# A change to a kernel

A Trainium2 kernel in raw Bass. Each change is traced through the code before it is run; then its result is given, and at the end why.

## The kernel

This version passes the check below. Parts that the changes do not touch are left out, as marked.

~~~python
import concourse.bass as bass
from concourse import mybir
from contextlib import ExitStack
def build(nc, x, pairs, weight_rows, edges, tails, mats_dram, rows_dram, bias_rows, cols, w_edge, out, N, E, F, FE):
    mats = list(mats_dram)
    fp32, bf16, fp16, i32 = mybir.dt.float32, mybir.dt.bfloat16, mybir.dt.float16, mybir.dt.int32
    ALU, ACT, AX = mybir.AluOpType, mybir.ActivationFunctionType, mybir.AxisListType
    P, U = 128, 8
    GE = P * U
    NG = -(-E // GE)
    NG += -NG % 4
    NT = NG * U
    FT, RT = E // P, E % P
# ... lines 14 to 19 left out
    NP = NB * P
# ... lines 21 to 30 left out
    BW = VW * WN
# ... lines 32 to 41 left out
    WBLK, WFIRST = 20, 40
# ... lines 43 to 47 left out
    with ctx:
# ... lines 49 to 52 left out
        def sem(name):
            return ctx.enter_context(nc.semaphore(name))
        table = nc.dram_tensor("table", (NP, F), fp32, kind="Internal").ap()
        qtable = nc.dram_tensor("qtable", (AW, 3 * F), bf16, kind="Internal").ap()
# ... lines 57 to 63 stand in the diff
        parts_dram = nc.dram_tensor("parts_dram", (NP, 3 * F), bf16, kind="Internal").ap()
# ... lines 65 to 67 left out
        TAB = sb("TAB", [P, NB, F])
        aggX = sb("aggX", [F + 1, AW])
        aggT = aggX[0:F, :]
# ... lines 71 to 77 stand in the diff
        w6 = sb("w6", [KE, UH, F], bf16)
# ... lines 79 to 81 left out
        identb = sb("identb", [P, P], bf16)
# ... lines 83 to 109 left out
        msq = sb("msq", [F, 1])
# ... lines 111 to 131 left out
        EA_END = NG * 2 * KE * 2
# ... lines 133 to 145 left out
        assert 2 * CB * F * 4 + CB * P * 4 + CB * F * 2 <= first.at - key_at - (NT - GT) * 2 - 32
        l_rows_sb = first(3 * F, bf16)
        R1 = first(F)
        tt3 = [late(CB * F).rearrange("p (b f) -> p b f", f=F) for i in range(2)]
# ... lines 150 to 161 stand in the diff
        wadj = third(NB * PB).rearrange("p (b n) -> p b n", n=PB)
        assert third.at >= EA_END
        ew_all = third(NT).rearrange("p (g u) -> p g u", u=U)
        wrows = [third(U * F).rearrange("p (u f) -> p u f", f=F) for i in range(4)]
# ... lines 166 to 176 stand in the diff
            assert fourth[0] <= NB * F
            return TAB[:, :, :].rearrange("p b f -> p (b f)")[:, fourth[0] - n:fourth[0]]
        wkey, wslo, wslo_h, wwin = in_tab(NTW), in_tab(NTW), in_tab(NTW // 2).bitcast(fp16), in_tab(NVW * NVT)
        wgat = in_tab(NWG * U)
# ... lines 181 to 187 stand in the diff
        wsrchot = [gathot[i // 4][:, :, :].rearrange("p u n -> p (u n)").bitcast(fp32)[:, (i % 4) * P:(i % 4 + 1) * P] for i in range(WKEYS)]
        wruns = work[3][:, 0:NVW * P]
        tail = spare[:, NB * F:NP]
# ... lines 191 to 199 left out
        ps01 = pb("ps01", [P, 8, P])
        ps23 = pb("ps23", [P, 8, P])
        ps45 = pb("ps45", [P, 8, P])
        ps67 = pb("ps67", [P, 8, P])
        ps6 = ps67[:, 0:4, :].rearrange("p b n -> p (b n)")
        ps7 = ps67[:, 4:8, :].rearrange("p b n -> p (b n)")
# ... lines 206 to 214 left out
        class Chain:
# ... lines 216 to 221 left out
            def done(self):
                assert self.n == self.length, (self.n, self.length)
        loop_gate = sem("loop_gate")
        s_pad, s_dst, s_src, s_ea, s_w, s_const = sem("s_pad"), sem("s_dst"), sem("s_src"), sem("s_ea"), sem("s_w"), sem("s_const")
        s_sel, s_mask, s_pe, s_dve = sem("s_sel"), sem("s_mask"), sem("s_pe"), sem("s_dve")
# ... lines 227 to 234 stand in the diff
        run_a, run_b = scratch(NV * P), scratch(NV * P)
# ... lines 236 to 267 left out
        def turned_windows(ps, dest):
            front, back = ps
            return [(dest[:, 0:8 * NVT].rearrange("p (h w) -> p h w", h=2), front.rearrange("p (h b) n -> p h (b n)", h=2)[:, :, 0:4 * NVT]),
                    (dest[:, 8 * NVT:NW], flat(back)[:, 0:NW - 8 * NVT])]
        step = {}
# ... lines 273 to 286 stand in the diff
                    eng.wait_ge(s_sel, 6)
                    link(nc.vector.tensor_copy(w6[:, :, :], wf))
                    link(nc.vector.tensor_tensor(wm, wf, w6[:, :, :], ALU.subtract))
                    link(nc.vector.tensor_scalar(wpart, w6[:, :, :], rowsel[:, 0:1], None, ALU.mult))
                    link(nc.vector.tensor_copy(w6[:, :, :], wm))
                    link(nc.vector.tensor_tensor(wf, wm, w6[:, :, :], ALU.subtract))
                    link(nc.vector.scalar_tensor_tensor(out=wpart, in0=w6[:, :, :], scalar=rowsel[:, 1:2], in1=wpart, op0=ALU.mult, op1=ALU.add))
# ... lines 294 to 299 stand in the diff
                eng.wait_ge(s_first, 16)
# ... lines 301 to 305 left out
                eng.wait_ge(s_pad, 5)
# ... lines 307 to 403 left out
            @block.gpsimd
# ... lines 405 to 411 stand in the diff
                eng.memset(rowsel, 1.0).then_inc(s_const, 1)
# ... lines 413 to 433 left out
                def fetch_runs(h, after):
                    eng.wait_ge(s_dve, after)
                    eng.sem_inc(loop_gate, 1)
# ... lines 437 to 446 left out
            def _(eng):
                eng.dma_start(first_i, edges["dst"][0:1, :].to_broadcast([P, FT])).then_inc(s_first, 16)
# ... lines 449 to 456 stand in the diff
                    eng.dma_start(brow[0:1, i, :], rows_dram[name].rearrange("(a f) -> a f", a=1)).then_inc(s_bias, 16)
                eng.dma_start(X[:, 0:NB - 1, :], x[0:(NB - 1) * P, :].rearrange("(b p) f -> p b f", p=P)).then_inc(s_w, 16)
                eng.dma_start(X[0:N - (NB - 1) * P, NB - 1, :], x[(NB - 1) * P:N, :]).then_inc(s_w, 16)
                for i, name in enumerate(mats):
# ... lines 461 to 465 left out
                for c in range(PARTS):
                    for u in range(UH):
                        o = (c * UH + u) * FE
# ... lines 469 to 476 stand in the diff
                eng.wait_ge(s_dve, step["groups"])
                nc.tensor.transpose(ps01[0:NG, 0, :], gmin, ident[:, :])
                nc.tensor.transpose(ps01[0:NG, 4, :], gmax, ident[:, :]).then_inc(s_pe, 1)
# ... lines 480 to 502 left out
            def _(eng):
                eng.wait_ge(s_dve, step["first"])
                for v in range(NV):
                    if v:
                        eng.wait_ge(s_sign, v)
# ... lines 508 to 524 stand in the diff
        def passes(eng):
# ... lines 526 to 537 left out
        def start_phase(link, target):
# ... lines 539 to 541 left out
            link.eng.sem_inc(loop_gate, 1)
        def accumulate(eng, target, g, ps):
            at = eng.value_load(basek_i[0:1, bass.ds(g, 1)], min_val=0, max_val=NP)
# ... lines 545 to 554 left out
        stored, parts_out, chunk_free = sem("stored"), sem("parts_out"), sem("chunk_free")
# ... lines 556 to 562 stand in the diff
        l_rows = [sem(f"l_rows{r}") for r in range(1, ROUNDS)]
# ... lines 564 to 618 left out
        with nc.Block() as block:
            @block.sync
            def _(eng):
# ... lines 622 to 660 left out
                eng.dma_start(wkey, keys_dram[:, :]).then_inc(s_back, 16)
                eng.dma_start(wslo_h, slos_dram[:, :]).then_inc(s_back, 16)
                eng.dma_start(dst_w[:, 0:FT - WFIRST * U], edges["dst"][:, WFIRST * U:FT]).then_inc(s_back, 16)
                eng.dma_start(dst_w[0:RT, FT - WFIRST * U:FT + 1 - WFIRST * U], tails["dst"].rearrange("(p u) -> p u", u=1)).then_inc(s_back, 16)
# ... lines 665 to 672 stand in the diff
                eng.wait_ge(parts_out, 16 * NCH * (ROUNDS - 1))
            @block.gpsimd
            def _(eng):
# ... lines 676 to 679 left out
                def rem(n):
# ... lines 681 to 685 left out
                    nc.gpsimd.tensor_tensor(rem3[n % 2], rows_of(r)[:, b, :], Hs[:, b, 0:F], ALU.subtract).then_inc(rem_up, 1)
                def low(n):
# ... lines 688 to 690 left out
                    nc.gpsimd.tensor_tensor(Hs[:, b, 2 * F:3 * F], rem3[n % 2], Hs[:, b, F:2 * F], ALU.subtract).then_inc(parts_up, 1)
# ... lines 692 to 705 left out
                def stray_rows(r):
                    with eng.Fori(0, S) as i:
                        n = i + S * (r - 1)
                        eng.wait_ge(l_sum, n + S)
                        nc.gpsimd.tensor_copy(l_idx_sb[:, :], flat(idx_all[:, :, :])[:, bass.ds(i % NT, 1)]).then_inc(l_idx, 1)
                        eng.wait_ge(l_idx, n + 1)
                        eng.sem_inc(loop_gate, 1)
# ... lines 713 to 730 left out
                nc.gpsimd.memset(flat(ew_all)[:, FT:NT], 0.0).then_inc(zeroed, 1)
                eng.sem_inc(loop_gate, 1)
# ... lines 733 to 737 left out
            def _(eng):
                def count_row(c):
                    eng.wait_ge(counted, c + 1)
                    nc.scalar.activation(aggX[:, c * CW:(c + 1) * CW].rearrange("p (h n) -> p h n", h=2),
                                         row_ps[c % 3][0:F + 1, :, :].rearrange("p (h b) n -> p h (b n)", h=2)[:, :, 0:CW // 2],
                                         ACT.Copy).then_inc(deg_rows, 1)
                def evacuate(q):
# ... lines 745 to 750 left out
                    if 4 * j + 4 <= VW:
                        nc.scalar.activation(blk[g % 3][:, :, 4 * j * WN:(4 * j + 4) * WN].rearrange("p b (h d) -> p h b d", h=2), two,
                                             ACT.Copy).then_inc(evac, 1)
                    else:
                        nc.scalar.activation(blk[g % 3][:, :, 4 * j * WN:P], two[:, 0, :, 0:P - 4 * j * WN], ACT.Copy).then_inc(evac, 1)
                def hi(n):
# ... lines 757 to 764 left out
                    nc.scalar.activation(Hs[:, b, 0:F], rows_of(n // NCH + 1)[:, b, :], ACT.Copy).then_inc(hi_up, 1)
                def mid(n):
# ... lines 767 to 769 left out
                    nc.scalar.activation(Hs[:, b, F:2 * F], rem3[n % 2], ACT.Copy).then_inc(mid_up, 1)
                def turn(n):
                    c = n % NCH
                    eng.wait_ge(turn_up, n + 1)
                    nc.scalar.activation(aggT[:, c * CW:(c + 1) * CW], flat(turn_ps[0:F, 0:CB, :]), ACT.Copy).then_inc(turned, 1)
                def node_T(r, c):
# ... lines 776 to 778 left out
                    nc.scalar.activation(xT[0:F, :], flat(ps01[0:F, 0:CB, :]), ACT.Copy).then_inc(rb_x, 1)
# ... lines 780 to 789 left out
                for c in range(NCH):
# ... lines 791 to 797 stand in the diff
# ... lines 798 to 851 left out
            def _(eng):
                S = strays(eng)
                eng.sem_inc(l_acc, 1)
# ... lines 855 to 880 left out
                def into_nodes(n):
                    is_block, i = UNITS[n % NU]
                    if is_block:
                        at, wide = i * BW, BW
                    else:
                        at, wide = eng.value_load(gather_base[0:1, i:i + 1], min_val=0, max_val=NP), P
# ... lines 887 to 890 left out
                def stray_sums(r, n_next):
# ... lines 892 to 897 left out
                    with eng.Fori(0, S) as i:
# ... lines 899 to 903 left out
                        at = eng.value_load(basek_i[0:1, bass.ds(t // U, 1)], min_val=0, max_val=NP)
# ... lines 905 to 1079 left out
            def _(eng):
# ... lines 1081 to 1282 left out
            return GOT[r] + (k // NROW + 1) * (16 * U)
# ... lines 1284 to 1290 stand in the diff
        nd_sum, nd_read, nd_out = sem("nd_sum"), sem("nd_read"), sem("nd_out")
# ... lines 1292 to 1299 left out
        ttr = [work[1][:, 0:CB * F].rearrange("p (b f) -> p b f", f=F), work[3][:, 0:CB * F].rearrange("p (b f) -> p b f", f=F)]
# ... lines 1301 to 1307 stand in the diff
            bank = ((m + 1) * (PT // 2) + 3) % 4
            return flat((ps01, ps23)[bank // 2][0:F, bank % 2 * 4:bank % 2 * 4 + 4, :])[:, 0:PB]
        STEPS = PT + NB
        TOTAL = PAIRS * STEPS
        GROUP_AT = {(2 * k + 1) * TOTAL // (2 * NWG): k for k in range(NWG)}
        EDGE_AT = {(2 * e + 1) * TOTAL // (2 * NG): e for e in range(NG)}
# ... lines 1314 to 1323 left out
        def stddev(eng, tt3, s1, v1, root):
# ... lines 1325 to 1329 left out
            eng.sem_inc(loop_gate, 1)
# ... lines 1331 to 1338 left out
        with nc.Block() as block:
            @block.gpsimd
            def _(eng):
                S = strays(eng)
                with eng.Fori(0, S) as i:
                    n = i + S * (ROUNDS - 1)
                    eng.wait_ge(l_sum, n + S)
                    nc.gpsimd.tensor_copy(l_idx_sb[:, :], flat(idx_all[:, :, :])[:, bass.ds(i % NT, 1)]).then_inc(l_idx, 1)
                    eng.wait_ge(l_idx, n + 1)
                    eng.sem_inc(loop_gate, 1)
# ... lines 1349 to 1351 left out
                for k in range(NWG):
# ... lines 1353 to 1356 left out
                    eng.sem_inc(loop_gate, 1)
                    for u in range(U):
                        eng.indirect_dma_start(
                            out=wrows[k % NROW][:, u, :], out_offset=None, in_=table[:, :],
# ... lines 1361 to 1371 stand in the diff
                eng.wait_ge(p_tab, 16 * NCH)
            @block.scalar
            def _(eng):
                def new_rows(c):
# ... lines 1376 to 1378 left out
                    nc.scalar.activation(newT[c % 2][0:F, :], flat(ps45[0:F, 0:CB, :]), ACT.Copy).then_inc(p_xT, 1)
                def source_operands(c):
                    eng.wait_ge(p_pmm, c + 1)
                    nc.scalar.activation(TAB[:, c * CB:(c + 1) * CB, :], ps67[:, 0:CB, 0:F], ACT.Copy).then_inc(p_p, 1)
                def turned_rows(c):
# ... lines 1384 to 1386 left out
                    nc.scalar.activation(xT[0:F, :], flat(ps01[0:F, 0:CB, :]), ACT.Copy).then_inc(nd_xT, 1)
                def evacuate(q):
                    eng.wait_ge(built, BUILT0 + 2 * q + 2)
                    m, j = divmod(q, PT // 2)
# ... lines 1391 to 1401 stand in the diff
                        eng.wait_ge(est_done, e - 1)
                    if e:
                        eng.wait_ge(er_stat, e)
                    nc.scalar.activation(er_out[0:F, :], flat(er_banks[0:F, :, :]), ACT.Relu,
                                         bias=cvec("b_edge"), accum_out=erst[e % 2][:, 0:1]).then_inc(er_relu, 1)
                    eng.wait_ge(er_relu, e + 1)
# ... lines 1408 to 1423 stand in the diff
                    if 1 <= c <= NCH:
# ... lines 1425 to 1428 left out
            def _(eng):
                S = strays(eng)
                eng.wait_ge(s_back, 96)
# ... lines 1432 to 1460 left out
                def node_sums(c):
# ... lines 1462 to 1465 left out
                    eng.sem_inc(nd_evac, 1)
                    link(nc.vector.tensor_tensor(RB[:, cb, :], RB[:, cb, :], X[:, cb, :], ALU.add))
                    link.done()
                def stray_sums():
                    eng.sem_inc(loop_gate, 1)
                    with eng.Fori(0, S) as i:
                        n, t = i + S * ROUNDS, i % NT
                        link = Chain(eng, l_link, i * 5 + S * (4 * ROUNDS) + 3 * ROUNDS, 5)
                        eng.sem_inc(loop_gate, 1)
# ... lines 1475 to 1477 left out
                        at = eng.value_load(basek_i[0:1, bass.ds(t // U, 1)], min_val=0, max_val=NP)
                        eng.wait_ge(l_sum, n + 1)
                        eng.wait_ge(l_acc, n + 1)
                        nc.vector.tensor_tensor(aggT[:, bass.ds(at, P)], aggT[:, bass.ds(at, P)], sum_ps, ALU.add).then_inc(l_acc, 1)
# ... lines 1482 to 1486 left out
                def into_nodes(k, dense):
                    at = eng.value_load(group_base[0:1, WFIRST + k:WFIRST + k + 1], min_val=0, max_val=NP)
# ... lines 1489 to 1530 left out
                def first(c):
# ... lines 1532 to 1537 left out
                    eng.sem_inc(nd_read, 1)
                    ln_first(link, t, s1r[c % 2])
                    eng.sem_inc(nd_var, 1)
                    link.done()
                def second(c):
                    link = Chain(eng, nd_link, min(4 * c + 6, 4 * NCH - 1), 1)
                    ln_second(eng, link, lambda j: X[:, c * CB + j, :], ttr[c % 2], s1r[c % 2], v1r[c % 2], c).then_inc(nd_out, 1)
# ... lines 1545 to 1552 left out
            def _(eng):
                S = strays(eng)
                nc.tensor.matmul(ps45[:, 0, 0:F], ones_row[0:1, :], bias("L2b"), start=True, stop=True).then_inc(nd_bias, 1)
# ... lines 1556 to 1572 left out
                def stray_products():
                    eng.sem_inc(loop_gate, 1)
# ... lines 1575 to 1590 left out
                def apply(m, b):
                    if b == 0:
                        eng.wait_ge(evac, EVAC0 + (m + 1) * PT // 2)
# ... lines 1594 to 1612 stand in the diff
                    if k:
# ... lines 1614 to 1619 left out
                for c in range(NCH):
                    if c + 1 < NCH:
# ... lines 1622 to 1628 stand in the diff
                    t = built_at(s)
# ... lines 1630 to 1632 left out
                        apply(s // STEPS, s % STEPS - PT)
# ... lines 1634 to 1643 stand in the diff
                    if c > 1:
# ... lines 1645 to 1662 left out
                    last.then_inc(p_pmm, 1)
# ... lines 1664 to 1670 stand in the diff
# ... lines 1671 to 1677 left out
        def batchnorm(eng, link, total, square, count, gamma, beta, at, var_up, sd_up, n):
# ... lines 1679 to 1684 left out
            eng.sem_inc(var_up, 1)
# ... lines 1686 to 1690 left out
        def batch_stddev(eng, at, var_up, sd_up, n):
            eng.wait_ge(var_up, n + 1)
            nc.scalar.activation(bcol(at + 3), bcol(at + 3), ACT.Sqrt, bias=eps_col[0:F, 0:1]).then_inc(sd_up, 1)
# ... lines 1694 to 1722 left out
# ... lines 1723 to 1729 stand in the diff
        tabf = TAB[:, :, :].rearrange("p b f -> p (b f)")
        UF = U * F
        h32, hsum = [tabf[:, r * UF:(r + 1) * UF] for r in range(2)], big3[:, 0:UF]
        sqbuf = [work[1 + r][:, 0:UF].rearrange("p (u f) -> p u f", f=F) for r in range(2)]
        UW = U * WIN
        oh32 = [o.rearrange("p (u n) -> p u n", n=WIN) for o in (
            flat(oh[0])[:, 0:UW], flat(oh[1])[:, 0:UW], *(tabf[:, 2 * UF + i * UW:2 * UF + (i + 1) * UW] for i in range(2)))]
# ... lines 1737 to 1743 stand in the diff
        assert NODE_SQ + NCH < NODE_BN and max(NODE_AT) + 1 < NG
# ... lines 1745 to 1751 left out
        with nc.Block() as block:
            @block.gpsimd
            def _(eng):
                K = passes(eng)
                with eng.Fori(0, K) as k:
                    for g in range(NG):
                        eng.wait_ge(q["hs"], k * NG + max(g - NROW + 3, 2))
                        if g == NROW - 1:
                            eng.wait_ge(q_pass, k + 1)
                        eng.sem_inc(loop_gate, 1)
# ... lines 1762 to 1766 left out
            def _(eng):
# ... lines 1768 to 1778 left out
                with eng.Fori(0, K) as k:
                    eng.wait_ge(q_pass, k + 1)
                    eng.sem_inc(loop_gate, 1)
                    for g in range(NG):
# ... lines 1783 to 1788 stand in the diff
                edge_constants("scalar", eng)
                def node_rows(c):
# ... lines 1791 to 1793 left out
                    nc.scalar.activation(nodesT[c % 2][0:F, :], flat(psA[c % 2][0:F, 0:CB, :]), ACT.Copy).then_inc(p_xT, 1)
# ... lines 1795 to 1810 left out
                eng.sem_inc(loop_gate, 1)
# ... lines 1812 to 1820 stand in the diff
                        nc.scalar.activation(big[0:F, :], flat(ps01[0:F, :, :]), ACT.Relu, bias=cvec("b_edge")).then_inc(q["ers"], 1)
                    def messages(g, r):
                        wait("hs", g)
                        eng.wait_ge(summed, k * NG + MSG0 + g + 3)
                        nc.scalar.activation(h32[r], hsum, ACT.Relu).then_inc(q["relu"], 1)
                        wait("relu", g)
                        nc.scalar.activation(flat(sqbuf[r]), h32[r], ACT.Square).then_inc(q["sq"], 1)
                    def narrow_hots(g, s):
                        wait("oh", g)
                        wait("ohT", g - 2)
# ... lines 1831 to 1837 stand in the diff
# ... lines 1838 to 1841 left out
                    for g in range(NG):
# ... lines 1843 to 1849 stand in the diff
# ... lines 1850 to 1853 left out
            def _(eng):
                K = passes(eng)
                for name in names:
                    eng.sem_inc(q[name], 2)
                eng.sem_inc(acc_done, MSG0 - NWG + 2)
                eng.sem_inc(f_stat, 1)
# ... lines 1860 to 1862 left out
                nc.vector.tensor_copy(bias_bc[:, :], ps45[:, 0, 0:F]).then_inc(p_q, 1)
                eng.wait_ge(p_q, 1)
                def target_operands(c):
# ... lines 1866 to 1869 left out
                    eng.sem_inc(p_q, 1)
# ... lines 1871 to 1875 left out
                    nc.vector.tensor_tensor(lo, qf, mid, ALU.subtract).then_inc(p_split, 1)
# ... lines 1877 to 1886 left out
                with eng.Fori(0, K) as k:
# ... lines 1888 to 1894 left out
                    eng.sem_inc(q_pass, 1)
                    def wait(name, g):
                        eng.wait_ge(q[name], k * NG + g + 3)
                    def hots(g, s, free=False):
# ... lines 1899 to 1903 left out
                        last.then_inc(q["oh"], 1)
                    def transposed(g, r):
                        wait("ohT", g)
                        wait("pre", g - 1)
                        nc.vector.tensor_copy(flat(ohT_sb), flat(ohT_ps)).then_inc(q["ohTs"], 1)
                    def add_rows(g):
                        wait("pre", g)
                        wait("relu", g - 1)
                        eng.wait_ge(gathered[g % NROW], k * M_GATHERED[g % NROW] + (W_GATHERED[g % NROW] + (g // NROW + 1) * (16 * U)))
                        nc.vector.tensor_tensor(hsum.rearrange("p (u f) -> p u f", f=F), ps23[:, :, 0:F], rows[g % NROW][:, :, :], ALU.add).then_inc(q["hs"], 1)
# ... lines 1914 to 1919 left out
                        nc.vector.tensor_tensor(msq[:, :], msq[:, :], (ps6, ps7)[r][0:F, P:P + 1], ALU.add).then_inc(q["msq"], 1)
# ... lines 1921 to 1957 left out
                    wait("msq", NG - 1)
# ... lines 1959 to 1962 left out
            def _(eng):
                K = passes(eng)
                eng.sem_inc(summed, MSG0 - NWG + 4)
# ... lines 1966 to 1972 left out
                def products(c):
# ... lines 1974 to 1981 left out
                    nc.tensor.matmul(ps7[0:F, 0:CW - 4 * P], mat("Wnode"), nodesT[c % 2][0:F, 4 * P:CW], start=True, stop=True).then_inc(p_mm, 1)
                eng.wait_ge(bn_link, EDGE_LINKS)
                nc.tensor.matmul(ps45[:, 0, 0:F], ones_row[0:1, :], crow[0:1, :], start=True, stop=True).then_inc(bn_pe, 1)
# ... lines 1985 to 1989 left out
# ... lines 1990 to 2013 stand in the diff
                        wait("ohTs", g)
                        wait("hs", g - 1)
# ... lines 2016 to 2021 left out
                        last.then_inc(q["pre"], 1)
# ... lines 2023 to 2027 left out
                    def sums(g, s):
                        r = s % 2
                        wait("relu", g)
                        wait("sq", g)
                        if g - 2 in NODE_AT:
                            eng.wait_ge(nf_add, k * NADD + NODE_AT[g - 2] + 1)
                        wait("msq", g - 2)
# ... lines 2035 to 2066 left out
        with nc.Block() as block:
            @block.scalar
            def _(eng):
                nc.scalar.activation(spare[0:F, 0:HALF_N], aggT[:, 0:HALF_N], ACT.Relu, accum_out=bcol(39)).then_inc(f_half, 1)
# ... lines 2071 to 2074 left out
            def _(eng):
# ... lines 2076 to 2097 left out
                def second(c):
                    r = c % 2
                    link = Chain(eng, f_link, min(c + 2, NCH) * FIRST + c * LAST, LAST)
                    if c >= 2:
                        eng.wait_ge(f_dma, 16 * (c - 1))
                    ln_second(eng, link, lambda j: ot[r][:, j, :], ttf[r], s1r[r], v1r[r], c + root0).then_inc(f_out, 1)
                    link.done()
# ... lines 2105 to 2110 left out
            def _(eng):
# ... lines 2112 to 2122 left out
            def _(eng):
# ... lines 2124 to 2135 left out
def kernel(**inputs):
# ... lines 2137 to 2140 left out
    N, F = a["x"].shape
    E, FE = a["edge_attr_4"].shape
# ... lines 2143 to 2149 left out
    for part in ("edge", "node", "msg"):
        for kind in ("b", "g", "beta"):
# ... lines 2152 to 2154 left out
    def given(name, array):
        array = np.ascontiguousarray(array)
        arrays[f"in_{name}"] = array
        return nc.dram_tensor(f"in_{name}", array.shape, mybir.dt.from_np(array.dtype), kind="ExternalInput").ap()
    x = given("x", a["x"])
# ... lines 2160 to 2166 stand in the diff
    pairs = given("pairs", np.stack([a["src"], a["dst"]], axis=1))
    weight_rows = given("weight_rows", a["edge_weight"].reshape(E, 1))
    mats_dram = {k: given(k, v) for k, v in mats.items()}
# ... lines 2170 to 2174 left out
~~~

## The check

Each version is built for the chip and then run in the instruction-level simulator with its race detector on. The run must end, and the outputs must be finite and agree with the reference within bounds. A version can fail by a data race, a semaphore race, a deadlock, NaN or inf, wrong values, a read of memory that it has not written, or a refusal by the build. The simulator fills memory that was never written with NaN and refuses most reads of bytes that still belong to an earlier tile.

## Change 1, to the kernel above

~~~diff
--- before.py
+++ after.py
@@ -57,7 +57,13 @@
         degrow = nc.dram_tensor("degrow", (NB, P), fp32, kind="Internal").ap()
         UH, PARTS = U // 2, 6
         KE = PARTS * UH * FE
-        ea6_dram = nc.dram_tensor("ea6_dram", (P, NG * 2 * KE), bf16, kind="Internal").ap()
+        UF4 = UH * FE
+        ECH = P // UF4
+        EGC = NG // ECH
+        EPIECE = ((0, EGC - EGC // 2), (EGC - EGC // 2, EGC // 2))
+        ECOLS, E_PARTS = EGC * 2 * P, (0, 1, 2, 0, 1, 0)
+        assert P % UF4 == 0 and NG % ECH == 0 and len(E_PARTS) == PARTS and ECOLS == NT * FE
+        eaT_dram = nc.dram_tensor("eaT_dram", (ECH, KE, ECOLS), bf16, kind="Internal").ap()
         keys_dram = nc.dram_tensor("keys_dram", (P, NTW), fp32, kind="Internal").ap()
         slos_dram = nc.dram_tensor("slos_dram", (P, NTW), fp16, kind="Internal").ap()
         blocks_dram = nc.dram_tensor("blocks_dram", (NBLK, P, NB * P), bf16, kind="Internal").ap()
@@ -71,7 +77,7 @@
         spare = sb("spare", [P, NP])
         rT = spare[0:F, :]
         RB = spare[:, 0:NB * F].rearrange("p (b f) -> p b f", f=F)
-        ea_all = spare[:, 0:NT * FE].rearrange("p (g c) -> p g c", c=U * FE)
+        ea_all = spare[:, 0:ECOLS]
         M = sb("M", [F + 1, len(mats), F])
         brow = sb("brow", [1, len(bias_rows), F])
         col = sb("col", [F, len(cols)])
@@ -150,12 +156,16 @@
         xT = late(CB * P)
         sq_junk = late(CB * F, bf16).rearrange("p (b f) -> p b f", f=F)
         second = Carve(0, 4 * ARENA)
-        ea6 = second(NG * 2 * KE, bf16).rearrange("p (g c) -> p g c", c=2 * KE)
+        ea_part = [second(ECOLS, bf16) for i in range(3)]
+        assert second.at <= EA_END
+        second.at = 0
+        ea_chunk = [second(ECOLS, bf16)[0:KE, :].rearrange("p (g h e) -> p g h e", h=2, e=P) for i in range(2)]
+        assert second.at <= EA_END
+        second.at = EA_END
         w_all = second(NT).rearrange("p (g u) -> p g u", u=U)
         rows = [second(U * F).rearrange("p (u f) -> p u f", f=F) for i in range(4)]
         oh = [second(U * P).rearrange("p (u n) -> p u n", n=P) for i in range(2)]
         big, big2, big3 = second(GE), second(GE), second(GE)
-        eaT = [second(2 * P, bf16)[0:KE, :].rearrange("p (h e) -> p h e", h=2) for i in range(2)]
         qwin = [second(3 * F, bf16) for i in range(2)]
         rows += [r.rearrange("p (u f) -> p u f", f=F) for r in (second(U * F), work[0][:, 0:U * F])]
         third = Carve(0, 4 * ARENA)
@@ -166,11 +176,8 @@
         assert third.at <= run_end
         woh = [third(U * P).rearrange("p (u n) -> p u n", n=P) for i in range(2)]
         er_out = third(GE)
-        weaT = [third(2 * P, bf16)[0:KE, :].rearrange("p (h e) -> p h e", h=2) for i in range(2)]
         wrows += [r.rearrange("p (u f) -> p u f", f=F) for r in (third(U * F), work[3][:, 0:U * F])]
         stray_row = third(F)
-        EPC = 8
-        assert NG % EPC == 0
         fourth = [0]
         def in_tab(n):
             fourth[0] += n
@@ -181,7 +188,7 @@
         dst_w = in_tab(GE // 2)[:, 0:NWG * U].bitcast(i32)
         er_sq = dst_w.bitcast(bf16)
         assert NWG * U == GE // 2
-        ea_ring = [in_tab(EPC * KE).bitcast(bf16).rearrange("p (g c) -> p g c", c=2 * KE) for i in range(2)]
+        ea_ring = [in_tab(n * P).bitcast(bf16)[0:KE, :].rearrange("p (g h e) -> p g h e", h=2, e=P) for _, n in EPIECE]
         WKEYS = 7
         wkeyhot = [work_all[:, i * 2 * P:i * 2 * P + KWE] for i in range(WKEYS)]
         assert WKEYS * 2 * P <= 2 * CB * P and KW <= 2 * P
@@ -227,8 +234,10 @@
         s_act, s_less, s_ea6, s_bias = sem("s_act"), sem("s_less"), sem("s_ea6"), sem("s_bias")
         tabf = TAB[:, :, :].rearrange("p b f -> p (b f)")
         dst_i = tabf[:, 0:NT].bitcast(i32)
-        ea_rest = tabf[:, NT:NT * (FE + 1)].rearrange("p (g c) -> p g c", c=U * FE)
-        ea_h = [ea6[:, :, h * KE:(h + 1) * KE].rearrange("p g (c u f) -> p g c (u f)", c=PARTS, f=FE) for h in range(2)]
+        ea_rest = tabf[:, NT:NT + ECOLS]
+        FULL_H, LAST_T = FT // UH, FT % UH
+        assert FULL_H + 1 == NG * 2 and 0 < LAST_T < UH
+        EA_LOADS, EA_STORES = ECH + 2, ECH * PARTS
         NW = NV * NVT
         scratch = Carve(run_at, run_end)
         runs_i = scratch(NV * 2 * P).bitcast(i32)
@@ -273,14 +282,11 @@
         with nc.Block() as block:
             @block.vector
             def _(eng):
-                N_DVE = 94
+                N_DVE = 92
                 link = Chain(eng, s_dve, 0, N_DVE)
                 def less(n, out, full):
-                    eng.wait_ge(s_act, 2 * n + 2)
-                    for h in range(2):
-                        f4 = full.rearrange("p g (h c) -> p g h c", h=2)[:, :, h, :]
-                        o4 = out.rearrange("p g (h c) -> p g h c", h=2)[:, :, h, :]
-                        link(nc.vector.tensor_tensor(o4, f4, ea_h[h][:, :, n, :], ALU.subtract))
+                    eng.wait_ge(s_act, n + 1)
+                    link(nc.vector.tensor_tensor(out, full, ea_part[n], ALU.subtract))
                     eng.sem_inc(s_less, 1)
                 def edge_weights(link):
                     eng.wait_ge(s_w, 16 * (2 + len(mats) + len(BIAS_ROW) + len(cols) + PARTS * UH))
@@ -294,6 +300,7 @@
                     link(nc.vector.tensor_copy(w6[:, :, :], wf))
                     link(nc.vector.scalar_tensor_tensor(out=wpart, in0=w6[:, :, :], scalar=rowsel[:, 2:3], in1=wpart, op0=ALU.mult, op1=ALU.add))
                     link(nc.vector.tensor_copy(w6[:, :, :], wpart))
+                nc.vector.memset(spare[P - P // 4:P, ECOLS - P:ECOLS], 0.0).then_inc(s_pad, 1)
                 eng.wait_ge(s_const, 7)
                 link(nc.vector.tensor_copy(bound[:, :], bound_i))
                 link(nc.vector.tensor_scalar(bound_lo[:, :], bound[:, :], -0.5, None, ALU.add))
@@ -405,7 +412,6 @@
             def _(eng):
                 eng.memset(dst_i[:, FT:NT], int(FAR)).then_inc(s_pad, 1)
                 eng.memset(flat(idx_all[:, :, :])[:, FT:NT], 0).then_inc(s_pad, 1)
-                eng.memset(spare[:, FT * FE:NT * FE], 0.0).then_inc(s_pad, 1)
                 eng.memset(X[:, NB - 1:NB, :], 0.0).then_inc(s_pad, 1)
                 eng.memset(wf, 0.0).then_inc(s_pad, 1)
                 eng.memset(ident[:, :], 0.0).then_inc(s_const, 1)
@@ -449,8 +455,11 @@
                 eng.dma_start(dst_i[:, 0:FT], edges["dst"]).then_inc(s_dst, 16)
                 eng.wait_ge(s_pad, 5)
                 eng.dma_start(dst_i[0:RT, FT:FT + 1], tails["dst"].rearrange("(p u) -> p u", u=1)).then_inc(s_dst, 16)
-                eng.dma_start(spare[:, 0:FT * FE], edges["ea"]).then_inc(s_ea, 16)
-                eng.dma_start(spare[0:RT, FT * FE:(FT + 1) * FE], tails["ea"].rearrange("(p u) -> p u", u=FE)).then_inc(s_ea, 16)
+                for c in range(ECH):
+                    at, wide = c * ECOLS, min(ECOLS, FULL_H * P - c * ECOLS)
+                    eng.dma_start(spare[c * UF4:(c + 1) * UF4, 0:wide], edges["ea"][:, at:at + wide]).then_inc(s_ea, 16)
+                eng.dma_start(spare[P - UF4:P - UF4 + LAST_T * FE, ECOLS - P:ECOLS], edges["ea_last"]).then_inc(s_ea, 16)
+                eng.dma_start(spare[P - UF4 + LAST_T * FE:P - UF4 + (LAST_T + 1) * FE, ECOLS - P:ECOLS - P + RT], tails["ea"]).then_inc(s_ea, 16)
                 eng.dma_start(flat(idx_all[:, :, :])[:, 0:FT], edges["src"]).then_inc(s_src, 16)
                 eng.dma_start(flat(idx_all[:, :, :])[0:RT, FT:FT + 1], tails["src"].rearrange("(p u) -> p u", u=1)).then_inc(s_src, 16)
                 for i, name in enumerate(bias_rows):
@@ -469,8 +478,12 @@
                         eng.dma_start(wf[o:o + FE, u, :], w_edge).then_inc(s_w, 16)
                 eng.wait_ge(s_w, 16 * (2 + len(mats) + len(BIAS_ROW) + len(cols) + PARTS * UH))
                 eng.wait_ge(s_src, 32)
-                eng.wait_ge(s_act, 18)
-                eng.dma_start(ea6_dram[:, :], ea6.rearrange("p g c -> p (g c)")).then_inc(s_ea6, 16)
+                for part in range(3):
+                    eng.wait_ge(s_act, part + 1)
+                    for row in range(PARTS):
+                        if E_PARTS[row] == part:
+                            for c in range(ECH):
+                                eng.dma_start(eaT_dram[c, row * UF4:(row + 1) * UF4, :], ea_part[part][c * UF4:(c + 1) * UF4, :]).then_inc(s_ea6, 16)
             @block.tensor
             def _(eng):
                 eng.wait_ge(s_const, 7)
@@ -508,17 +521,11 @@
                     nc.scalar.activation(first_lt, first_f, ACT.Sign, bias=bound_lo[:, v:v + 1], scale=-1.0,
                                          accum_out=within[:, v:v + 1]).then_inc(s_sign, 1)
                 eng.wait_ge(s_pad, 5)
-                eng.wait_ge(s_ea, 32)
-                for part, src4, after in ((0, ea_all, 0), (1, ea_rest, 1), (2, ea_rest, 2)):
+                eng.wait_ge(s_ea, 16 * EA_LOADS)
+                for part, source, after in ((0, ea_all, 0), (1, ea_rest, 1), (2, ea_rest, 2)):
                     if after:
                         eng.wait_ge(s_less, after)
-                    for h in range(2):
-                        nc.scalar.activation(ea_h[h][:, :, part, :], src4.rearrange("p g (h c) -> p g h c", h=2)[:, :, h, :],
-                                             ACT.Copy).then_inc(s_act, 1)
-                    eng.wait_ge(s_act, 2 * part + 2)
-                for dest, part in ((3, 0), (4, 1), (5, 0)):
-                    for h in range(2):
-                        nc.scalar.activation(ea_h[h][:, :, dest, :], ea_h[h][:, :, part, :], ACT.Copy).then_inc(s_act, 2)
+                    nc.scalar.activation(ea_part[part], source, ACT.Copy).then_inc(s_act, 1)
                 eng.wait_ge(s_pe, 3)
                 nc.scalar.activation(flat(bias_all[:, :, :]), flat(ps45[:, 0:4, :])[:, 0:5 * F], ACT.Copy).then_inc(s_bias, 1)
                 eng.wait_ge(s_bias, 16 * len(bias_rows) + 1)
@@ -556,7 +563,7 @@
         keys_out, w_runs, ea_in = sem("keys_out"), sem("w_runs"), [sem(f"ea_in{i}") for i in range(2)]
         prod, prod_read, e_link = sem("prod"), sem("prod_read"), sem("e_link")
         centre, squared, sd_up = sem("centre"), sem("squared"), sem("sd_up")
-        inv_link, s_back, s_rest = sem("inv_link"), sem("s_back"), sem("s_rest")
+        inv_link, s_back = sem("inv_link"), sem("s_back")
         rb_T, rb_x, rb_mm, rb_done, rb_link = sem("rb_T"), sem("rb_x"), sem("rb_mm"), sem("rb_done"), sem("rb_link")
         l_idx, l_hot, l_sum, l_acc, l_link = sem("l_idx"), sem("l_hot"), sem("l_sum"), sem("l_acc"), sem("l_link")
         ROUNDS = 5
@@ -665,8 +672,8 @@
                 eng.wait_ge(zeroed, 8 + 2 * NCH)
                 eng.dma_start(flat(ew_all)[:, 0:FT], edges["ew"]).then_inc(s_back, 16)
                 eng.dma_start(flat(ew_all)[0:RT, FT:FT + 1], tails["ew"].rearrange("(p u) -> p u", u=1)).then_inc(s_back, 16)
-                for i in range(2):
-                    eng.dma_start(ea_ring[i].rearrange("p g c -> p (g c)"), ea6_dram[:, i * EPC * 2 * KE:(i + 1) * EPC * 2 * KE]).then_inc(ea_in[i], 16)
+                for i, (g, n) in enumerate(EPIECE):
+                    eng.dma_start(ea_ring[i].rearrange("p g h e -> p (g h e)"), eaT_dram[0, :, g * 2 * P:(g + n) * 2 * P]).then_inc(ea_in[i], 16)
                 for c in range(NEARLY, NCH):
                     store_table(c)
                 eng.wait_ge(stored, 16 * NCH)
@@ -791,7 +798,7 @@
                     count_row(c)
                 eng.wait_ge(deg_up, 1)
                 nc.scalar.activation(dinv[:, :], deg[:, :], ACT.Sqrt, bias=one_col[:, 0:1]).then_inc(deg_sd, 1)
-                eng.wait_ge(s_ea6, 16)
+                eng.wait_ge(s_ea6, 16 * EA_STORES)
                 def first_blocks(c):
                     evacuate(2 * c)
                     evacuate(2 * c + 1)
@@ -1284,7 +1291,7 @@
         W_GATHERED = [GOT[r] + -(-(NWG - r) // NROW) * (16 * U) for r in range(NROW)]
         M_GATHERED = [-(-(NG - r) // NROW) * (16 * U) for r in range(NROW)]
         k_link = sem("k_link")
-        eaT_ps, eaT_sb, er_ps = sem("eaT_ps"), sem("eaT_sb"), sem("er_ps")
+        er_ps, m_ea = sem("er_ps"), [sem("m_ea0"), sem("m_ea1")]
         er_relu, er_stat, est_done = sem("er_relu"), sem("er_stat"), sem("est_done")
         nd_bias = sem("nd_bias")
         nd_T, nd_xT, nd_mm, nd_evac, ND0 = rb_T, rb_x, rb_mm, rb_done, 2 * NCH
@@ -1301,7 +1308,6 @@
         s1r, v1r = [small[:, 0:CB], small[:, 8:8 + CB]], [small[:, 16:16 + CB], small[:, 24:24 + CB]]
         ws_rel, ws_w, ok_col = small[:, 40:41], small[:, 48:49], small[:, 56:57]
         sum_ps = ps6[0:F, 0:P]
-        ea_ps2 = ps7[0:KE, 0:P].bitcast(bf16).rearrange("p (h e) -> p h e", h=2)
         er_banks = ps45
         build_ps = [flat(t[:, 4 * i:4 * i + 4, :])[:, 0:2 * KW].rearrange("p (b d) -> p b d", d=2 * WN) for t in (ps01, ps23) for i in range(2)]
         def dense_ps(m):
@@ -1361,11 +1367,13 @@
                             in_offset=bass.IndirectOffsetOnAxis(ap=idx_all[:, WFIRST + k, u:u + 1], axis=0)).then_inc(gathered[k % NROW], 16)
             @block.sync
             def _(eng):
-                for i in range(2, NG // EPC):
-                    eng.wait_ge(eaT_ps, EPC * (i - 1))
-                    eng.dma_start(ea_ring[i % 2].rearrange("p g c -> p (g c)"), ea6_dram[:, i * EPC * 2 * KE:(i + 1) * EPC * 2 * KE]).then_inc(ea_in[i % 2], 16)
+                for c in range(1, ECH):
+                    for i, (g, n) in enumerate(EPIECE):
+                        eng.wait_ge(er_ps, (c - 1) * EGC + g + n)
+                        eng.dma_start(ea_ring[i].rearrange("p g h e -> p (g h e)"), eaT_dram[c, :, g * 2 * P:(g + n) * 2 * P]).then_inc(ea_in[i], 16)
                 eng.wait_ge(wapplied, PAIRS)
-                eng.dma_start(ea6.rearrange("p g c -> p (g c)"), ea6_dram[:, :]).then_inc(s_rest, 16)
+                for c in range(2):
+                    eng.dma_start(ea_chunk[c].rearrange("p g h e -> p (g h e)"), eaT_dram[c, :, :]).then_inc(m_ea[c], 16)
                 for c in range(NCH):
                     eng.wait_ge(p_p, c + 1)
                     eng.dma_start(table[c * CW:(c + 1) * CW, :].rearrange("(b p) f -> p b f", p=P), TAB[:, c * CB:(c + 1) * CB, :]).then_inc(p_tab, 16)
@@ -1391,11 +1399,6 @@
                     if m and j == 0:
                         eng.wait_ge(wapplied, m)
                     nc.scalar.activation(wadj[:, :, 2 * j * WN:2 * (j + 1) * WN], build_ps[q % 4], ACT.Copy).then_inc(evac, 1)
-                def edge_rows(e):
-                    eng.wait_ge(eaT_ps, e + 1)
-                    if e >= 2:
-                        eng.wait_ge(er_ps, e - 1)
-                    nc.scalar.activation(weaT[e % 2][:, :, :], ea_ps2, ACT.Copy).then_inc(eaT_sb, 1)
                 def edge_sums(e):
                     eng.wait_ge(er_ps, e + 1)
                     if e >= 2:
@@ -1408,16 +1411,12 @@
                     nc.scalar.activation(er_sq[0:F, :], er_out[0:F, :], ACT.Square, accum_out=erst[e % 2][:, 1:2]).then_inc(er_stat, 1)
                 for c in range(NCH):
                     turned_rows(c)
-                edge_rows(0)
                 for s in range(TOTAL):
                     t = built_at(s)
                     if t is not None and t % 2:
                         evacuate(t // 2)
                     if s in EDGE_AT:
-                        e = EDGE_AT[s]
-                        if e + 1 < NG:
-                            edge_rows(e + 1)
-                        edge_sums(e)
+                        edge_sums(EDGE_AT[s])
                 for c in range(NCH + 2):
                     if c < NCH:
                         stddev(eng, ttr[c % 2], s1r[c % 2], v1r[c % 2], c)
@@ -1594,19 +1593,15 @@
                     last = nc.tensor.matmul(dense_ps(m), X[:, b, :], wadj[:, b, :], start=b == 0, stop=b == NB - 1)
                     if b == NB - 1:
                         last.then_inc(wapplied, 1)
-                def edge_rows(e):
-                    if e % EPC == 0:
-                        eng.wait_ge(ea_in[e // EPC % 2], 16 * (e // (2 * EPC) + 1))
-                    if e:
-                        eng.wait_ge(eaT_sb, e)
-                    nc.tensor.transpose(ea_ps2[:, 0, :], ea_ring[e // EPC % 2][:, e % EPC, 0:KE], identb[:, :])
-                    nc.tensor.transpose(ea_ps2[:, 1, :], ea_ring[e // EPC % 2][:, e % EPC, KE:2 * KE], identb[:, :]).then_inc(eaT_ps, 1)
                 def edge_features(e):
-                    eng.wait_ge(eaT_sb, e + 1)
+                    c, g = divmod(e, EGC)
+                    i = int(g >= EPIECE[1][0])
+                    if g == EPIECE[i][0]:
+                        eng.wait_ge(ea_in[i], 16 * (c + 1))
                     if e:
                         eng.wait_ge(er_relu, e)
                     for u in range(U):
-                        last = nc.tensor.matmul(er_banks[0:F, u, :], w6[:, u % UH, :], weaT[e % 2][:, u // UH, :], start=True, stop=True)
+                        last = nc.tensor.matmul(er_banks[0:F, u, :], w6[:, u % UH, :], ea_ring[i][:, g - EPIECE[i][0], u // UH, :], start=True, stop=True)
                     last.then_inc(er_ps, 1)
                 def sums(k):
                     eng.wait_ge(gathot_up, HOT0 + k + 1)
@@ -1622,7 +1617,6 @@
                         turn_rows(c + 1)
                     node_product(c)
                 eng.wait_ge(k_link, 11)
-                edge_rows(0)
                 stray_products()
                 eng.wait_ge(nd_evac, ND0 + NCH)
                 for s in range(TOTAL):
@@ -1634,10 +1628,7 @@
                     if s in GROUP_AT:
                         sums(GROUP_AT[s])
                     if s in EDGE_AT:
-                        e = EDGE_AT[s]
-                        if e + 1 < NG:
-                            edge_rows(e + 1)
-                        edge_features(e)
+                        edge_features(EDGE_AT[s])
                 eng.wait_ge(acc_done, NWG)
                 eng.wait_ge(added, PAIRS)
                 def result_product(c):
@@ -1664,7 +1655,6 @@
                 for c in range(3):
                     result_product(c)
                 eng.wait_ge(er_relu, NG)
-                eng.wait_ge(eaT_sb, NG)
                 for c in range(NCH):
                     turn_result(c)
                     if c + 3 < NCH:
@@ -1723,7 +1713,7 @@
         Q_STORED = [16 * (NCH - NCH // 2) + 16, 16 * (NCH // 2) + 16]
         v_link = sem("v_link")
         MSG0 = NG + 24
-        names = "oh ohb eaT eaTs ohT ohTs er ers pre hs relu sq msq".split()
+        names = "oh ohb ohT ohTs er ers pre hs relu sq msq".split()
         q = {name: sem(f"q_{name}") for name in names}
         q_win = [sem("q_win0"), sem("q_win1")]
         q_pass, f_stat, f_deg = sem("q_pass"), sem("f_stat"), sem("f_deg")
@@ -1737,7 +1727,6 @@
         ohb = [tabf[:, 2 * UF + 2 * UW:2 * UF + 3 * UW].bitcast(bf16)[:, r * UW:(r + 1) * UW].rearrange("p (u n) -> p u n", n=WIN) for r in range(2)]
         ohT_sb = big2[0:WIN, :].bitcast(bf16)[:, 0:GE].rearrange("p (u e) -> p u e", e=P)
         ohT_ps = ps45[0:WIN, 0:4, :].rearrange("p b n -> p (b n)").bitcast(bf16).rearrange("p (u e) -> p u e", e=P)
-        ea_ps = ps45[0:KE, 4, :].bitcast(bf16).rearrange("p (h e) -> p h e", h=2)
         NODE_SQ, NODE_BN, NODE_MM, NODE_TILES = 4, 12, 14, 3
         NADD = -(-NB // NODE_TILES)
         NODE_AT = {NODE_MM + 2 * i: i for i in range(NADD)}
@@ -1783,6 +1772,13 @@
                         at = eng.value_load(basek_i[0:1, g:g + 1], min_val=0, max_val=NP)
                         eng.wait_ge(q["pre"], k * NG + g + 1)
                         eng.dma_start(qwin[g % 2][0:WIN, :], qtable[bass.ds(at, WIN), :]).then_inc(q_win[g % 2], 16)
+                        if g % EGC == EGC - 1:
+                            c = g // EGC
+                            eng.wait_ge(q["er"], k * NG + g + 3)
+                            eng.dma_start(ea_chunk[c % 2].rearrange("p g h e -> p (g h e)"), eaT_dram[(c + 2) % ECH, :, :]).then_inc(m_ea[c % 2], 16)
+                    for i in range(2):
+                        eng.wait_ge(m_ea[i], k * (ECH // 2 * 16) + (ECH // 2 + 1) * 16)
+                        eng.sem_inc(loop_gate, 1)
             @block.scalar
             def _(eng):
                 K = passes(eng)
@@ -1812,9 +1808,6 @@
                 with eng.Fori(0, K) as k:
                     def wait(name, g):
                         eng.wait_ge(q[name], k * NG + g + 3)
-                    def operands(g, r):
-                        wait("eaT", g)
-                        nc.scalar.activation(eaT[r][:, :, :], ea_ps, ACT.Copy).then_inc(q["eaTs"], 1)
                     def features(g, r):
                         wait("er", g)
                         wait("pre", g - 1)
@@ -1831,7 +1824,6 @@
                         nc.scalar.activation(flat(ohb[s % 2]), flat(oh32[s]), ACT.Copy).then_inc(q["ohb"], 1)
                     for g in range(2):
                         narrow_hots(g, g)
-                        operands(g, g)
                         features(g, g)
                     def ones_below(c):
                         nc.scalar.activation(spare[F:F + 1, c * CW:(c + 1) * CW], one_col[F:F + 1, 0:1].to_broadcast([1, CW]), ACT.Copy)
@@ -1843,7 +1835,6 @@
                         messages(g, g % 2)
                         if g + 2 < NG:
                             narrow_hots(g + 2, (g + 2) % 4)
-                            operands(g + 2, g % 2)
                             features(g + 2, g % 2)
                         if NODE_SQ <= g < NODE_SQ + NCH:
                             ones_below(g - NODE_SQ)
@@ -1990,24 +1981,22 @@
                 eng.wait_ge(p_xT, 2 * NCH)
                 eng.wait_ge(p_r, NCH)
                 eng.wait_ge(p_q, NCH + 1)
-                eng.wait_ge(s_rest, 16)
                 with eng.Fori(0, K) as k:
                     def wait(name, g):
                         eng.wait_ge(q[name], k * NG + g + 3)
                     def operands(g, s):
                         r = s % 2
-                        wait("eaTs", g - 1)
-                        nc.tensor.transpose(ea_ps[:, 0, :], ea6[:, g, 0:KE], identb[:, :])
-                        nc.tensor.transpose(ea_ps[:, 1, :], ea6[:, g, KE:2 * KE], identb[:, :]).then_inc(q["eaT"], 1)
                         wait("ohb", g)
                         wait("ohTs", g - 1)
                         for u in range(U):
                             last = nc.tensor.transpose(ohT_ps[:, u, :], ohb[r][:, u, :], identb[:, :])
                         last.then_inc(q["ohT"], 1)
-                        wait("eaTs", g)
+                        c, e = divmod(g, EGC)
+                        if e == 0:
+                            eng.wait_ge(m_ea[c % 2], k * (ECH // 2 * 16) + (c // 2 + 1) * 16)
                         wait("ers", g - 1)
                         for u in range(U):
-                            last = nc.tensor.matmul(ps01[0:F, u, :], w6[:, u % UH, :], eaT[r][:, u // UH, :], start=True, stop=True)
+                            last = nc.tensor.matmul(ps01[0:F, u, :], w6[:, u % UH, :], ea_chunk[c % 2][:, e, u // UH, :], start=True, stop=True)
                         last.then_inc(q["er"], 1)
                     def preact(g, r, half):
                         wait("ers", g)
@@ -2160,7 +2149,13 @@
     P = 128
     full = E // P
     edges, tails = {}, {}
-    for name, array in (("src", a["src"]), ("dst", a["dst"]), ("ea", a["edge_attr_4"]), ("ew", a["edge_weight"])):
+    UH = 4
+    whole, last = full // UH * UH, full % UH
+    attr = a["edge_attr_4"]
+    edges["ea"] = given("ea_tiles", attr[:whole * P].reshape(whole // UH, UH, P, FE).transpose(1, 3, 0, 2).reshape(UH * FE, whole // UH * P))
+    edges["ea_last"] = given("ea_last", attr[whole * P:full * P].reshape(last, P, FE).transpose(0, 2, 1).reshape(last * FE, P))
+    tails["ea"] = given("ea_tail", attr[full * P:].T)
+    for name, array in (("src", a["src"]), ("dst", a["dst"]), ("ew", a["edge_weight"])):
         width = array.size // E
         edges[name] = given(f"{name}_tiles", array[:full * P].reshape(full, P, width).transpose(1, 0, 2).reshape(P, full * width))
         tails[name] = given(f"{name}_tail", array[full * P:].reshape(-1))
~~~

### Trace

1. The diff in order.
- DRAM: `ea6_dram` becomes `eaT_dram` (ECH, KE, ECOLS).
- SBUF: `ea_all` is the whole `spare[:, 0:ECOLS]`; `ea6` gives way to `ea_part` x3 and `ea_chunk` x2; `eaT` and `weaT` go; `ea_ring` changes shape.
- Block 1: `less` has one op, N_DVE 94 to 92; the pad memset moves from GpSimd to Vector; there are ECH+2 loads on `s_ea`, `s_act` counts 1 to 3, and there are 48 stores on `s_ea6`.
- Block 2: ring loads read `eaT_dram[0]`; Scalar waits `16 * EA_STORES`.
- Block 3: transposes through ps7 go; `er_ps` paces ring refills; `m_ea` replaces `s_rest`.
- Message loop: transposes through `ea_ps` go; PE reads `ea_chunk`, refilled by sync.
- Host: transposed inputs.

2. Sizes. `edge_attr_4` suggests FE = 4: UF4 = 16, ECH = 8, KE = 96. `NWG * U == GE // 2` gives NWG = 64; with WFIRST = 40, NG = 104 and NT = 832. Then EGC = 13, EPIECE = ((0,7),(7,6)), ECOLS = 13*256 = 3328 = 832*4, so that assertion holds. `FULL_H + 1 == NG * 2` needs FT//4 = 207 and FT%4 nonzero. E is not printed, so this assertion stays a small build risk.

3. Does the host layout match? `transpose(1, 3, 0, 2)` gives row u*FE+f and column tile4*128+p. Group g, half h sits at column (2g+h)*128, and chunk c starts at c*26 half groups, which is group 13c. Rows of `eaT_dram` are row*16+u*4+f, the same as w6's `o = (c * UH + u) * FE`. `E_PARTS` (0,1,2,0,1,0) repeats the old copies 3<-0, 4<-1, 5<-0. The values agree.

4. Is every element of `spare[:, 0:3328]` written? Chunks 0..6 fill partitions 0..111. For chunk 7, wide = min(3328, 26496-23296) = 3200. Columns 3200..3327 of partitions 112..127 come from `ea_last`, `ea_tail` and, for the rest, the memset on partitions 96..127. The memset also covers chunk 6's partitions 96..111, but sync runs `eng.wait_ge(s_pad, 5)` before every load. Increments: four GpSimd memsets plus one Vector memset make 5, so a wait of 5 can be met only by all of them. Start partition 96 is a quadrant start. No NaN source remains here.

5. `s_ea`: 8+1+1 = 10 DMAs, and Scalar waits 16*10 = 160. That is the full total, so partial completions cannot satisfy it.

6. Splitting. Scalar writes part 0 from `ea_all` (s_act 1). `less(0)` waits 1 and s_less becomes 1. Scalar reads `ea_rest` (s_act 2). `less(1)` waits 2, so an in-place write of `ea_rest` follows Scalar's read. Part 2 follows s_less 2. Two calls, one op less each, give 94-2 = 92. The calls themselves are left out; a third call would have needed 91, and no third residual is used, as parts are only 0..2. The Vector memset is outside Chain and does not count. The removed Scalar self-waits guarded copies that read `ea_h`; those copies are gone.

7. Stores. `s_act >= part+1` precedes the reads of `ea_part[part]`; writes to DRAM are disjoint; 8*(3+2+1) = 48 = EA_STORES. Scalar's wait for 768 is the full total. Does block 2's read of `eaT_dram[0]` have an order after the stores? Sync waits `zeroed >= 8 + 2*NCH`; the path from Scalar to it lies in omitted lines. The changed wait sits at the same place as the one that covered `ea6_dram`, and demands all the stores, so whatever route existed carries the same meaning. The route itself cannot be verified here.

8. Space. `ea_part` ends at 3*6656 = 19968 bytes, `ea_chunk` at 13312; EA_END = 104*2*96*2 = 39936. Both lie inside the bytes of the old `ea6`, so no new region is touched. `second.at = EA_END` keeps w_all, rows, oh and big in place; qwin and the fifth rows tile drop 1024 bytes into the freed eaT, and the third carve's tail drops likewise. Could a fifth row tile now meet live `er_out`? Second's tail starts at about 39936+3328+12288+8192+12288 = 76032. The third carve's offsets depend on PB and omitted lines, so no clash is shown.

9. `ea_ring`: (7+6)*128 = 1664 floats against 2*8*96 = 1536, 128 floats more in TAB. `assert fourth[0] <= NB * F` guards an overflow by in_tab calls before the last. `ea_rest` already needs NB*F >= 832+3328 = 4160. The other in_tab sizes depend on NTW, NVW and NVT, which are not printed, so the total cannot be formed; the extra 512 bytes remain a modest risk.

10. Ring in block 3. Block 2 loads chunk 0: both ea_in = 16. PE at e=0 waits ea_in[0] 16, at e=7 ea_in[1] 16. Refill (c=1, i=0) waits er_ps 0+0+7 = 7, after groups 0..6 finished; PE at e=13 waits 32. Refill (1,1) waits er_ps 13; PE at e=20 waits 32. Last in slot 0: (7,0) waits 6*13+7 = 85, PE at e=91 waits 128. Each slot has one load in flight and its own semaphore, and er_ps is on a matmul; the Trainium skill's TensorE page states that matmuls complete in program order. Does a refill wait on something PE cannot reach? PE runs e=7..12 from the other slot, so it does not.

11. Operands: w6[:, u, :] is [96, F] bf16, moving is [96, 128] bf16 from partition 0, output [F, 128] fp32 within a bank. The `er_relu` wait still guards er_banks. Removed eaT_sb waits guarded only weaT and ps7. Before TAB is overwritten, PE has passed all edge groups, and Scalar waits `p_pmm`.

12. `ea_chunk` fill: `wapplied >= PAIRS` ends PE's reads of wadj, which covers these bytes per `assert third.at >= EA_END`. The loads give m_ea = 16 each.

13. Message loop, k=0. PE at g=0 waits m_ea[0] 16, g=13 m_ea[1] 16. Sync at g=12 waits q["er"] 15 (initial 2 plus 13 groups), then loads chunk 2 into slot 0, reaching 32; PE at g=26 waits (2//2+1)*16 = 32. Sync at g=25 loads chunk 3; PE at 39 waits m_ea[1] 32. At g=90 and 103 chunks 0 and 1 return: 16+64 = 80, equal to the end wait (4+1)*16. Pass k=1 starts with PE waiting 64+16 = 80. It balances.

14. Can sync at g=12 deadlock? It needs er(12), which needs ohTs(11), which needs pre(10), which needs qwin 10, already issued; qwin 13 is not on that path. At g=103 the wait needs er(103) with qwin 103 issued. At the end sync waits only for its own DMAs. Closed.

15. Removed `wait("eaTs")` guarded eaT and ea_ps alone. The WAR on ps01 keeps `wait("ers", g - 1)`. `names` lost both keys; no printed line uses them, and identb still serves the ohT transposes.

16. Weighing. No fault appears. The riskiest access is sync's refill of `ea_chunk[c % 2]` inside the loop; `eng.wait_ge(q["er"], k * NG + g + 3)` and PE's `m_ea` wait close it. What remains is the unprinted TAB total, the assertion on E, and omitted orderings. The forecast is a pass.

Verdict before the run: it passes the check (chance of passing: 84 in 100).

### Result

The version passed the check. It also gave the right result on a Trainium2 chip.

## Why change 1 passed

A near version failed with a data race:

~~~text
RaceCondition: Serialization hazard (Pool instruction with Q7 core 6 writing SBUF partitions 96-111 then Pool instruction with Q7 core 0 writing SBUF partitions 96-111): the earlier instruction is Pool instruction #6 and engine Pool is only synchronized with Pool instructions through #4 when the current instruction issues; two Q7 cores both reading, or both writing, the same 16 SBUF partitions at the same time can corrupt data and hang the Pool engine (seen on trn2 hardware). Make the Pool engine wait for the earlier instruction's completion before it issues the current one.
Earlier instruction:
[cut]
~~~

From that version to this one:

~~~diff
--- before.py
+++ after.py
@@ -301,4 +301,5 @@
                     link(nc.vector.scalar_tensor_tensor(out=wpart, in0=w6[:, :, :], scalar=rowsel[:, 2:3], in1=wpart, op0=ALU.mult, op1=ALU.add))
                     link(nc.vector.tensor_copy(w6[:, :, :], wpart))
+                nc.vector.memset(spare[P - P // 4:P, ECOLS - P:ECOLS], 0.0).then_inc(s_pad, 1)
                 eng.wait_ge(s_const, 7)
                 link(nc.vector.tensor_copy(bound[:, :], bound_i))
@@ -412,5 +413,4 @@
                 eng.memset(dst_i[:, FT:NT], int(FAR)).then_inc(s_pad, 1)
                 eng.memset(flat(idx_all[:, :, :])[:, FT:NT], 0).then_inc(s_pad, 1)
-                eng.memset(spare[P - P // 4:P, ECOLS - P:ECOLS], 0.0).then_inc(s_pad, 1)
                 eng.memset(X[:, NB - 1:NB, :], 0.0).then_inc(s_pad, 1)
                 eng.memset(wf, 0.0).then_inc(s_pad, 1)
~~~

The easiest break was the new zero fill of `spare[P - P // 4:P, ECOLS - P:ECOLS]`, partitions 96 to 127. This version runs it as `nc.vector.memset(...).then_inc(s_pad, 1)`, so no Q7 core touches it.

In the near version it stood on GpSimd after `eng.memset(flat(idx_all[:, :, :])[:, FT:NT], 0)`, with no printed wait between them. In a Pool compute instruction the cores are counted from the operand's start partition. The `idx_all` memset starts at 0, so core 6 writes partitions 96-111; the `spare` memset starts at 96, so core 0 writes the same partitions. The message reports core 6, then core 0, with Pool synchronized only through #4 when #6 was the earlier instruction. It names no operands. The later instruction is the `spare` memset: it is the one line that the repair moves, and its start at 96 puts core 0 on 96-111. Which memset that starts at 0 is #6 is not named; the `idx_all` one, directly before it, fits, and the `X` memset comes after. The rule comes from the message, which has core 0 writing partitions 96-111. The GPSIMD page supports it in part: consecutive Pool instructions are not a barrier between cores.

The four remaining Pool memsets printed around `s_pad` give 4, Vector gives the fifth, and `eng.wait_ge(s_pad, 5)` still puts the fill before the loads of `ea`. Further on, one semaphore per `ea_chunk` slot and the `q["er"]` wait order the refills.

The trace in hindsight. The forecast was right. Step 4 came nearest: it recounted `s_pad` to 5 and placed the fill before the loads. It never asked why the memset left GpSimd, so the Q7 core hazard was not considered.

Step 9 is false where it says the assertion guards "in_tab calls before the last": `fourth[0] += n` precedes `assert fourth[0] <= NB * F` in the same call, so the last call is covered too. The semaphore counts recount correctly.

Step 2 rested on FE read from a name and on unprinted E. Steps 7, 8 and 9 rested on left-out ordering, carve offsets and sizes. The pass settles the build assertions and the TAB total, and shows no race on the `zeroed` route or from the shifted tiles.

To carry over. When a memset that starts at a nonzero partition is added among GpSimd memsets that start at partition 0, map each to its Q7 cores from its own start partition, and look for a completion wait between them or another engine doing the fill.
